# A change to a kernel

A Trainium2 kernel in raw Bass. Each change is traced through the code before it is run; then its result is given, and at the end why.

## The inputs

From the reference program:

~~~python
kernel_name = 'mk_xattn_ffn_d1_seqx_r4_acd5a2'
~~~

The reference program's inputs, by name, type and shape:

~~~text
x: float32 [16, 256, 256]
ctx_1024: float32 [16, 256, 256]
L0_xattn_Wq: float32 [256, 256]
L0_xattn_Wk: float32 [256, 256]
L0_xattn_Wv: float32 [256, 256]
L0_xattn_Wo: float32 [256, 256]
L0_ffn_gate_w: float32 [2, 256]
L0_ffn_w1: float32 [2, 256, 1024]
L0_ffn_b1: float32 [2, 1024]
L0_ffn_w2: float32 [2, 1024, 256]
L0_ffn_b2: float32 [2, 256]
L0_ffn_sw1: float32 [256, 1024]
L0_ffn_sb1: float32 [1024]
L0_ffn_sw2: float32 [1024, 256]
L0_ffn_sb2: float32 [256]
~~~

## The kernel

This version passes the check below. Parts that the changes do not touch are left out, as marked.

~~~python
from contextlib import ExitStack
import concourse.bass as bass
from concourse import mybir
ALU = mybir.AluOpType
ACT = mybir.ActivationFunctionType
AX_X = mybir.AxisListType.X
F32 = mybir.dt.float32
F32R = mybir.dt.float32r
BF16 = mybir.dt.bfloat16
I32 = mybir.dt.int32
P = 128
BATCH, SEQ, D = 16, 256, 256
HEADS, HD = 16, 16
PAIRS = HEADS // 2
BLOCK = 64
NBLK = SEQ // BLOCK
HIDDEN = 1024
EXPERTS = 3
DC = D // P
TT = SEQ // P
HT = HIDDEN // P
UNITS = HT // 2
CHUNK = 2 * P
TILE = TT * P
YCOLS = D + 4
QUEUE = BATCH * SEQ + TILE
QROWS = 2 * QUEUE
SKIPPED = 1 << 20
FIRST_LEFT, SECOND_LEFT = BATCH, BATCH + 1
# ... lines 30 to 32 left out
HROW = 64
SLOTS3 = 3 * HD
ROWS = SLOTS3 + 2 * NBLK
DOUBLES = PAIRS * TT // 2
# ... lines 37 to 40 left out
OTHERS = ([("mT", 0), ("xT", 0), ("k", 0), ("xr", 0), ("q", 0)] + ST_JOBS
          + [("at", 0)])
# ... lines 43 to 49 stand in the diff
BANK |= {("rk", 0): 2, ("wo", 0): 2, ("v", 0): 1, ("x2T", 0): 2}
EVACUATED = {
# ... lines 52 to 58 stand in the diff
W2_PIECES = EXPERTS * HT // 2
EARLY_PIECES = 4
# ... lines 61 to 63 left out
SEMS = (
# ... lines 65 to 70 left out
    "xT_full q_full k_full v_full s_full mT_full st_full pv_done at_full wo_full x2T_full xr_full rk_full "
    "hid_full w2_done table_full "
    "proj_hi xT_hi q_hi k_hi c_hi v_copied mT_hi exp_done log_done guessed at_hi x2_hi xr_hi relu_done stage_hi table_relu "
# ... lines 74 to 84 left out
def xattn_ffn(nc, x, ctxT, wT, w1, w2, b1, b2, gate_w, ident, indicator, blocksum, headsum, places, out):
    with ExitStack() as ctx:
# ... lines 87 to 90 left out
        sem = {name: ctx.enter_context(nc.semaphore(name)) for name in SEMS}
        wp_hi, wp_lo = sb("wp_hi", [P, 4, DC, D]), sb("wp_lo", [P, 4, DC, D])
        W1 = sb("W1", [P, EXPERTS, UNITS, 2, DC, CHUNK])
        w2_hi, w2_lo = sb("w2_hi", [P, EXPERTS * HT, D]), sb("w2_lo", [P, EXPERTS * HT, D])
        id32 = sb("id32", [P, P])
# ... lines 96 to 99 left out
        bsum, hsum = sb("bsum", [P, 32]), sb("hsum", [P, NBLK, 32])
        xin, x1 = sb("xin", [P, TT, D]), sb("x1", [P, TT, D])
        xhat1, xhat2 = sb("xhat1", [P, TT, D]), sb("xhat2", [P, TT, D])
# ... lines 103 to 108 left out
        T = sb("T", [P, PAIRS, SEQ])
        qn = T[:, 0:4, :].rearrange("p (part c) t -> p part c t", part=2)
        kn = T[:, 4:8, :].rearrange("p (part c) t -> p part c t", part=2)
        QP, KP = sb("QP", [P, PAIRS, SEQ]), sb("KP", [P, PAIRS, SEQ])
# ... lines 113 to 116 left out
        Xs, Xr = sb("Xs", [P, 2, DC, SEQ]), sb("Xr", [P, 2, DC, SEQ])
# ... lines 118 to 126 left out
        count, next0, next1 = sb("count", [P, 1]), sb("next0", [P, 1]), sb("next1", [P, 1])
        which, ahead, taken = sb("which", [P, 1]), sb("ahead", [P, 1]), sb("taken", [P, 1])
        chosen = sb("chosen", [P, 4], I32)
        left = sb("left", [P, 4], I32)
        work = ps("work", [P, WORK_BANKS, 512])
        nd = ps("nd", [P, 2, 2, SEQ])
        hid, acc = ps("hid", [P, 2, 2, SEQ]), ps("acc", [P, TT, D])
        scratch_q = nc.dram_tensor("scratch_q", [2, D, SEQ], F32, kind="Internal").ap()
        scratch_k = nc.dram_tensor("scratch_k", [2, D, SEQ], F32, kind="Internal").ap()
# ... lines 136 to 153 left out
        def loaded(n):
            return sem[f"stage_loaded{SLOTS[n]}"], 16 * SLOTS[:n + 1].count(SLOTS[n])
        def by_vector(n):
            return n % 2 == 1 and n < 2 * STAGES
        def low_done(n):
            return (sem["stage_lo_dve" if by_vector(n) else "stage_lo_pool"],
                    sum(by_vector(m) == by_vector(n) for m in range(n + 1)))
        def slot_pieces(k):
            return range(EARLY_PIECES + 2 * (k - 1), EARLY_PIECES + 2 * k)
        def low_half(g, a):
            by_dve = tile_unit(BATCH - 2, 2)
            if type(g) is int and g >= by_dve:
                return sem["last_low"], 2 * (g - by_dve) + a + 1
            return sem["hl_done"], 2 * g + a + 1
# ... lines 168 to 176 stand in the diff
            return UNITS * n + u if type(n) is int and n < 2 else 2 * UNITS * (n - 1) + u
        def tile_unit(m, u):
            if type(m) is int and m >= BATCH - 1:
                return tile_unit(BATCH - 3, u) + UNITS * (m - BATCH + 4)
            if type(m) is int and m == BATCH - 2:
                return tile_unit(BATCH - 3, u) + UNITS
            return 2 * UNITS * m + UNITS + u
        block = ctx.enter_context(nc.Block())
        def spread_q(engine, half):
            for slot, part in enumerate((0, 1, 0)):
                src = scratch_q[part].rearrange("(p s d) t -> s d p t", s=2, d=HD)
                for s in range(2):
                    r, ps = HROW * s + HD * slot, slice(4 * half, 4 * half + 4)
                    engine.dma_start(QP[r:r + HD, ps, :], src[s][:, ps]).then_inc(sem[f"q_spread{half}"], 16)
        @block.sync
        def _(sp):
            def load_x(n, first=False):
                if not first:
                    sp.wait_ge(sem["ln1_done"], n)
                sp.dma_start(xin[:, :, :], x[n].rearrange("(t p) d -> p t d", p=P)).then_inc(sem["x_loaded"], 16)
# ... lines 197 to 200 left out
            def load_ctx(n, first=False):
                if not first:
                    sp.wait_ge(sem["c_lo"], n)
                sp.dma_start(ctx_in[:, :, :], ctxT[n].rearrange("(c p) t -> p c t", p=P)) \
                    .then_inc(sem["ctx_loaded"], 16)
            def bounce(n, part_done, parts, scratch, done):
                sp.wait_ge(sem[part_done], n + 1)
                sp.dma_start(scratch.rearrange("h (c p) t -> p h c t", p=P), parts).then_inc(sem[done], 16)
            def spread_k(half):
                for slot, part in enumerate((0, 0, 1)):
                    src = scratch_k[part].rearrange("(p s d) t -> s d p t", s=2, d=HD)
                    for s in range(2):
                        r, ps = HROW * s + HD * slot, slice(4 * half, 4 * half + 4)
                        sp.dma_start(KP[r:r + HD, ps, :], src[s][:, ps]).then_inc(sem[f"k_spread{half}"], 16)
# ... lines 215 to 220 left out
            def shift(n):
                sp.wait_ge(sem["m_lo"], n + 1)
                rows = HEADS * NBLK
                for t in range(TT):
                    sp.dma_start(scratch_m[:, :, P * t:P * t + P].rearrange("h r q -> r h q"),
                                 mT[rows * t:rows * t + rows, :, :]).then_inc(sem["m_bounced"], 16)
# ... lines 227 to 236 left out
            def load_w1(dst, expert, u, done="w1_loaded"):
                sp.dma_start(dst[:, u].rearrange("p h c k -> p (h c k)"), w1q[bass.ds(expert, 1), u]
                             .rearrange("o p k -> (o p) k")).then_inc(sem[f"{done}{u}"], 16)
# ... lines 240 to 247 left out
            def load_tile(m, at=0):
# ... lines 249 to 253 left out
                for u in range(UNITS):
                    if first:
                        sp.wait_ge(sem["w1_stored"], 32)
                    else:
                        sp.wait_ge(sem["hid_full"], tile_unit(m - 1, u) + 1)
# ... lines 259 to 262 left out
                if not first:
                    sp.wait_ge(sem["relu_done"], 2 * tile_unit(m - 1, UNITS - 1) + 2)
# ... lines 265 to 299 left out
            load_x(0, first=True)
            load_projection(0)
            load_ctx(0, first=True)
            sp.dma_start(id32[:, :], ident).then_inc(sem["ident_loaded"], 16)
# ... lines 304 to 307 left out
            for dst, src in ((bias1[:, :], b1), (bsum[:, :], blocksum), (hsum[:, :, :], headsum),
                             (gate[:, :, :], bass.AP(tensor=gate_w.tensor, offset=0, ap=[[0, P], [D, 2], [1, D]])),
                             (x1[:, 1, :], bass.AP(tensor=b2.tensor, offset=0, ap=[[0, P], [1, D]])),
                             (flat(mT), bass.AP(tensor=b2.tensor, offset=D, ap=[[0, P], [1, D]])),
# ... lines 312 to 317 stand in the diff
            sp.wait_ge(sem["first_k_bounced"], 16)
            for half in range(2):
# ... lines 320 to 327 stand in the diff
            iteration(1, False, False, True)
            iteration(2, True, False, True)
            iteration(3, True, True, True)
            with sp.Fori(4, BATCH - 2) as i:
                iteration(i, True, True, True)
            iteration(BATCH - 2, True, True, True, loads=False)
            row = iteration(BATCH - 1, True, True, False)
            last = BATCH - 1
            load_tile_y(last - 1, row)
            sp.wait_ge(sem["placed"], BATCH)
# ... lines 338 to 340 left out
            pad = flat(T)[:, 0:TT * YCOLS].rearrange("p (t d) -> p t d", t=TT)
            for e in range(2):
                after = sp.value_load(left[0:1, 2 + e:3 + e], min_val=0, max_val=QROWS - TILE)
                sp.dma_start(xq[bass.ds(after, TILE), :].rearrange("(t p) d -> p t d", p=P), pad[:, :, 0:D]) \
# ... lines 345 to 355 stand in the diff
            load_tile_y(last, row)
            sp.wait_ge(sem["xr_full"], SECOND_LEFT - 1)
            load_tile_x(SECOND_LEFT, rows[1])
            for m, row in zip((FIRST_LEFT, SECOND_LEFT), rows):
# ... lines 360 to 362 left out
        def _(pe):
            def claim(i, job, more=True, tile=True):
                whole = [j for j in CYCLE if BANK[j] == BANK[job] and (tile or j != ("xr", 0))]
                same = [j for j in whole if more or j not in NEXT_JOBS]
                at = same.index(job)
                before, iteration = (same[at - 1], i) if at else (whole[-1], i - 1)
# ... lines 369 to 390 stand in the diff
                transposes(bank, xhat1, "xT_full")
            def front_project(n, name, w, src_hi, src_lo, ready, bank=None, tile=True):
                bank = claim(n - 1, (name, 0), tile=tile) if bank is None else bank
                pe.wait_ge(sem[ready], n + 1)
                for o in range(DC):
                    cols = slice(P * o, P * o + P)
                    mm = split_product(bank[:, SEQ * o:SEQ * o + SEQ],
                                       [(wp_hi[:, w, c, cols], wp_lo[:, w, c, cols]) for c in range(DC)],
                                       [(src_hi[:, c, :], src_lo[:, c, :]) for c in range(DC)])
                mm.then_inc(sem[f"{name}_full"], 1)
            def front_v(n, bank=None):
                bank = claim(n - 1, ("v", 0)) if bank is None else bank
                for t in range(TT):
                    rows = slice(P * t, P * t + P)
                    mm = split_product(bank[:, D * t:D * t + D],
                                       [(c_hi[:, c, rows], c_lo[:, c, rows]) for c in range(DC)],
                                       [(wp_hi[:, 2, c, :], wp_lo[:, 2, c, :]) for c in range(DC)])
                mm.then_inc(sem["v_full"], 1)
            def scores(i, d, more=True):
# ... lines 410 to 413 left out
                else:
# ... lines 415 to 417 left out
                    elif type(i) is not int or i > 0:
                        pe.wait_ge(sem["t_done"], PAIRS * i)
# ... lines 420 to 423 left out
                for n in range(2):
                    for s in range(2):
                        rows = slice(HROW * s, HROW * s + SLOTS3)
                        mm = nc.tensor.matmul(banks[s][:, SEQ * n:SEQ * n + SEQ],
                                              R(QP[rows, 2 * g + n, P * t:P * t + P]), R(KP[rows, 2 * g + n, :]),
                                              start=True, stop=True)
                        if n == 1:
                            mm.then_inc(sem["s_full"], 1)
            def visit(i, v, more=True):
                if type(i) is int and i == 0 and v == 1:
                    pe.wait_ge(sem["max_done"], 2)
                scores(i, 2 * v, more)
                scores(i, 2 * v + 1, more)
            def maxima(i):
                bank = claim(i, ("mT", 0))
# ... lines 439 to 441 left out
            def scores_t(i, p, more):
# ... lines 443 to 445 left out
                for t in range(TT):
                    for s in range(2):
                        rows = slice(HROW * s, HROW * s + ROWS)
                        mm = nc.tensor.matmul(banks[s][:, SEQ * t:SEQ * t + SEQ], R(KP[rows, p, P * t:P * t + P]),
                                              R(QP[rows, p, :]), start=True, stop=True)
                        if t == TT - 1:
                            mm.then_inc(sem["st_full"], 1)
            def values(i, p):
                if p == 0:
                    pe.wait_ge(sem["v_copied"], i + 1)
                if p >= 2:
                    pe.wait_ge(sem["t_done"], PAIRS * i + p - 1)
                pe.wait_ge(sem["exp_done"], HEADS * i + 2 * p + 2)
                for kind in range(2):
                    for s in range(2):
                        for t in range(TT):
                            r = 32 * (2 * s + t)
                            mm = nc.tensor.matmul(nd[r:r + 32, p % 2, kind, :],
                                                  V[:, t, 2 * p + s, :] if kind == 0 else bsum[:, :],
                                                  PT[:, (2 * p + s) % 4, t, :], start=True, stop=True)
# ... lines 466 to 478 stand in the diff
                wo_hi, wo_lo = wp_hi[:, 3], wp_lo[:, 3]
                for part, weights, ready in ((a_hi, (wo_hi, wo_lo), "at_hi"), (a_lo, (wo_hi,), "at_lo")):
                    pe.wait_ge(sem[ready], i + 1)
                    for t in range(TT):
                        for c in range(DC):
                            for w in weights:
                                first = part is a_hi and t == 0 and c == 0 and w is wo_hi
                                mm = nc.tensor.matmul(bank[:, D * t:D * t + D], R(part[:, c, P * t:P * t + P]),
                                                      R(w[:, c, :]), start=first,
                                                      stop=part is a_lo and c == DC - 1, skip_group_check=True)
                mm.then_inc(sem["wo_full"], 1)
# ... lines 490 to 496 stand in the diff
            def ranks(n, bank):
                pe.wait_ge(sem["masked"], n + 1)
                nc.tensor.matmul(bank[:, 0:TT], before16[:, :], mask[:, :], start=True, stop=False,
                                 skip_group_check=True)
                nc.tensor.matmul(bank[:, 1:3], ones16[:, :], mask[:, 0:1].to_broadcast([P, 2]), start=False,
# ... lines 502 to 515 stand in the diff
                    for a in range(2):
                        if h is hh:
                            pe.wait_ge(sem["relu_done"], 2 * g + a + 1)
                        else:
                            pe.wait_ge(*low_half(g, a))
                        for w in parts:
                            row = w[:, bass.ds(first_row + 2 * u + a, 1), :]
                            for t in range(TT):
                                first = fresh and h is hh and a == 0 and t == 0 and w is w2_hi
                                mm = nc.tensor.matmul(acc[:, t, :], R(h[:, u % 2, a, P * t:P * t + P]),
                                                      R(row), start=first,
                                                      stop=u == UNITS - 1 and h is hl and a == 1,
                                                      skip_group_check=True)
# ... lines 529 to 536 stand in the diff
                        pe.wait_ge(sem["r_done"], n - 1)
                    elif type(n) is not int or n > 2:
                        pe.wait_ge(sem["r_done"], n - 2)
                    elif n > 0:
                        pe.wait_ge(sem["level_sum"], n)
                down(shared_unit(n, u), u, 0, u == 0)
            def tile_up(m, u, weights=W1[:, 1], tokens=Xr):
                if u == 0:
                    pe.wait_ge(sem["xr_lo"], m)
                if type(m) is not int or m < FIRST_LEFT:
# ... lines 547 to 549 left out
                up(tile_unit(m, u), u, weights, tokens)
            def tile_down(m, u, expert):
                if u == 0:
                    if type(m) is int and m >= BATCH - 2 and m != BATCH - 1:
                        pe.wait_ge(sem["r_done"], m - 1)
                    else:
                        pe.wait_ge(sem["y_done"], m + 2 if type(m) is not int or m < BATCH - 1 else BATCH)
# ... lines 557 to 562 left out
            def table(e):
                pe.wait_ge(sem["y_done"], e + 1)
                for h, parts, ready in ((hh, (w2_hi, w2_lo), "table_relu"), (hl, (w2_hi,), "table_lo")):
                    pe.wait_ge(sem[ready], e + 1)
                    chunks = h[:, :, :, :].rearrange("p u a (k m) -> p (u a k) m", m=P)
                    for k in range(HT):
                        for w in parts:
                            mm = nc.tensor.matmul(acc[:, e, :], R(chunks[:, k, :]), R(w[:, HT * (1 + e) + k, :]),
                                                  start=h is hh and k == 0 and w is w2_hi,
                                                  stop=h is hl and k == HT - 1, skip_group_check=True)
                mm.then_inc(sem["table_full"], 1)
            def fill(n, m, tile, p, expert):
                if tile:
                    way, u = FILLED.get(p, (None, 0))
                    if way == "up":
# ... lines 578 to 580 left out
                elif n >= 0 and p in (1, 3):
                    shared_down(n, 2 + p // 2)
            def iteration(i, shared, tile, more):
                n, m = i - 1, i - 2
                visit(i, 1, more)
                if shared:
# ... lines 587 to 601 stand in the diff
                    front_project(i + 1, "k", 1, c_hi, c_lo, "c_lo")
# ... lines 603 to 614 stand in the diff
                elif shared:
                    shared_up(n, 3)
                scores_t(i, 0, more)
                for p in range(PAIRS):
                    if more or p != 0:
                        fill(n, m, tile, p, expert)
                    if p + 1 < PAIRS:
# ... lines 622 to 625 left out
                elif shared:
# ... lines 627 to 659 left out
            visit(0, 0)
# ... lines 661 to 666 left out
            with pe.Fori(4, BATCH - 1) as i:
                iteration(i, True, True, True)
            expert = iteration(BATCH - 1, True, True, False)
# ... lines 670 to 676 stand in the diff
            shared_up(last, 0)
            tile_down(last - 1, 3, expert)
            shared_up(last, 1)
# ... lines 680 to 690 stand in the diff
            for (m, weights, tokens), after in zip(tiles, tiles[1:] + (None,)):
                tile_down(m, 0, expert)
                tile_up(m, 2, weights, tokens)
                tile_down(m, 1, expert)
                if after:
                    tile_tokens(after[0], work[:, (after[0] - last) % 2, :])
                tile_up(m, 3, weights, tokens)
# ... lines 698 to 705 left out
        def _(act):
            def high(i, full, src, dst, done, scale=1.0):
                act.wait_ge(sem[full], i + 1)
                nc.scalar.activation(R(dst), src, ACT.Copy, scale=scale).then_inc(sem[done], 1)
            def work_bank(name, shape="p (c t) -> p c t"):
                return work[:, BANK[(name, 0)], :].rearrange(shape, c=2)
# ... lines 712 to 717 left out
            def front_v(n, src_v=None):
                src_v = work_bank("v") if src_v is None else src_v
                act.wait_ge(sem["v_full"], n + 1)
                for b in range(2):
                    rows = slice(BLOCK * b, BLOCK * b + BLOCK)
# ... lines 723 to 730 left out
            def split_high(n):
                act.wait_ge(*loaded(n))
                nc.scalar.activation(R(pieces[n][1]), stage(n, pieces[n][1]), ACT.Copy).then_inc(sem["stage_hi"], 1)
            def exps(i, j):
                act.wait_ge(sem["st_full"], HEADS * i + j + 1)
                if j % 2 == 0:
                    act.wait_ge(sem["pv_done"], PAIRS * i + max(j // 2 - 1, 0))
                nc.scalar.activation(PT[:, j % 4].rearrange("p t q -> p (t q)"), work[:, BANK[("st", j)], :],
                                     ACT.Exp).then_inc(sem["exp_done"], 1)
            def guess_inverse(i, p):
                act.wait_ge(sem["pv_done"], PAIRS * i + p + 1)
                nc.scalar.activation(guess[:, p % 2], nd[:, p % 2, 1, :], ACT.Ln).then_inc(sem["log_done"], 1)
                act.wait_ge(sem["log_done"], guess_count(i, p))
                nc.scalar.activation(guess[:, p % 2], guess[:, p % 2], ACT.Exp, scale=-1.0).then_inc(sem["guessed"], 1)
            def relu(g, u, bias):
                act.wait_ge(sem["hid_full"], g + 1)
                if type(g) is not int or g >= 2:
                    act.wait_ge(*low_half(g - 2, 1))
                    act.wait_ge(sem["w2_done"], g - 1)
                for a in range(2):
                    for dst in (h32[:, u % 2, a, :], R(hh[:, u % 2, a, :])):
                        last = nc.scalar.activation(dst, hid[:, u % 2, a, :], ACT.Relu,
                                                    bias=bias[:, 2 * u + a:2 * u + a + 1])
                    last.then_inc(sem["relu_done"], 1)
            def shared_relu(n, u):
                relu(shared_unit(n, u), u, bias1[:, 0:HT])
            def tile_relu(n, u):
                if u == 0:
                    act.wait_ge(sem["bias_loaded"], 16 * n)
                relu(tile_unit(n, u), u, bsel)
# ... lines 761 to 767 stand in the diff
                cols = bias1[:, HT * (1 + e):HT * (2 + e), None].to_broadcast([P, HT, P])
                for h in (h32[:, :, :, :], R(hh[:, :, :, :])):
# ... lines 770 to 774 left out
            def splits(i, k):
                if type(i) is int and i == 0:
                    for n in slot_pieces(k):
                        split_high(n)
            def iteration(i, shared, tile, more):
                n, m = i - 1, i - 2
                if more and shared:
# ... lines 782 to 794 stand in the diff
                    front_k(i + 1)
                if tile:
                    tile_high(m, work_bank("xr"))
# ... lines 798 to 804 left out
                elif shared:
                    shared_relu(n, UNITS - 1)
                if not shared:
# ... lines 808 to 834 left out
                else:
                    tile_high(m + 1, work_bank("v"))
# ... lines 837 to 847 left out
            front_x(0, work[:, 2, :].rearrange("p (c t) -> p c t", c=2))
            front_k(0, nd[:, 1])
# ... lines 850 to 863 stand in the diff
            iteration(3, True, True, True)
            with act.Fori(4, BATCH - 1) as i:
                iteration(i, True, True, True)
            iteration(BATCH - 1, True, True, False)
# ... lines 868 to 877 stand in the diff
            for (m, bias, tokens), after in zip(tiles, tiles[1:] + (None,)):
                relu(tile_unit(m, 2), 2, bias)
                if after:
                    tile_high(after[0], work[:, (after[0] - last) % 2, :].rearrange("p (c t) -> p c t", c=2), after[2])
                relu(tile_unit(m, 3), 3, bias)
                if after:
                    for u in (0, 1):
                        relu(tile_unit(after[0], u), u, after[1])
        @block.vector
        def _(dve):
            def low(i, hi_done, src, hi, dst, done, scale=1.0):
                dve.wait_ge(sem[hi_done], i + 1)
                nc.vector.scalar_tensor_tensor(out=R(dst), in0=src, scalar=scale, in1=hi, op0=ALU.mult,
                                               op1=ALU.subtract).then_inc(sem[done], 1)
            def work_bank(name):
                return work[:, BANK[(name, 0)], :].rearrange("p (c t) -> p c t", c=2)
# ... lines 894 to 909 left out
            def norm1_stats(n):
                dve.wait_ge(sem["x_loaded"], 16 * n + 16)
                norm_stats(n, xin, 0)
            def norm1_apply(n):
                if type(n) is not int or n > 0:
                    dve.wait_ge(sem["xT_full"], n)
                norm_apply(n, xin, xhat1, 0)
# ... lines 917 to 922 left out
            def maximum(i, j):
# ... lines 924 to 926 left out
                bank = work[:, BANK["s", j], :] if d % 2 == 0 else flat(nd[:, s])
# ... lines 928 to 931 left out
            def divide(i, p):
                dve.wait_ge(sem["pv_done"], PAIRS * i + p + 1)
                if p in guessed(i):
                    n = guess_count(i, p)
                    dve.wait_ge(sem["guessed"], n)
# ... lines 937 to 941 left out
                    nc.vector.scalar_tensor_tensor(out=T[:, p, :], in0=check[:, p % 2], scalar=2.0, in1=T[:, p, :],
                                                   op0=ALU.add, op1=ALU.mult).then_inc(sem["t_done"], 1)
                    return
                nc.vector.reciprocal(T[:, p, :], nd[:, p % 2, 1, :]).then_inc(sem["inverted"], 1)
                dve.wait_ge(sem["inverted"], inverses(i, p))
                nc.vector.tensor_tensor(T[:, p, :], nd[:, p % 2, 0, :], T[:, p, :], ALU.mult) \
                    .then_inc(sem["t_done"], 1)
            def residual(i):
                dve.wait_ge(sem["wo_full"], i + 1)
                dve.wait_ge(sem["res_loaded"], 16 * i + 16)
                nc.vector.tensor_tensor(x1[:, :, :], work_bank("wo"), x1[:, :, :], ALU.add) \
                    .then_inc(sem["x1_done"], 1)
            def norm2_stats(i):
                dve.wait_ge(sem["x1_done"], i + 1)
# ... lines 956 to 962 stand in the diff
                dve.wait_ge(sem["ln2_done"], i + 1)
                for t in range(TT):
                    last = nc.vector.tensor_tensor_reduce(
                        out=PT[:, e, t, :], in0=xhat2[:, t, :], in1=gate[:, e, :], scale=1.0, scalar=0.0,
# ... lines 967 to 969 left out
            def choose(i):
                dve.wait_ge(sem["gate_step"], i + 1)
                if type(i) is not int or i > 0:
# ... lines 973 to 975 left out
            def rank_tokens(n):
                dve.wait_ge(sem["rk_full"], n + 1)
                if type(n) is not int or n > 0:
                    dve.wait_ge(sem["placed"], n)
                bank = work[:, BANK["rk", 0], :]
# ... lines 981 to 987 stand in the diff
                dve.wait_ge(sem["w2_done"], shared_unit(n, UNITS - 1) + 1)
                if type(n) is not int or n > 0:
                    dve.wait_ge(sem["y_queued"], 32 * n)
                nc.vector.tensor_tensor(yp[:, :, 0:D], acc[:, :, :], x1[:, :, :], ALU.add)
                nc.vector.tensor_scalar(yp[:, :, D:D + 1].bitcast(I32), ids[:, :, None], float(-QUEUE), None,
                                        ALU.add).then_inc(sem["y_done"], 1)
            def move_ids(n):
                dve.wait_ge(sem["placed"], n + 1)
                nc.vector.tensor_scalar(ids[:, :], ids[:, :], float(SEQ), None, ALU.add) \
                    .then_inc(sem["ids_moved"], 1)
            def finish_tile(n):
                dve.wait_ge(sem["w2_done"], tile_unit(n, UNITS - 1) + 1)
# ... lines 1000 to 1002 left out
            def last_low(g, u):
                for a in range(2):
                    dve.wait_ge(sem["relu_done"], 2 * g + a + 1)
                    nc.vector.tensor_tensor(R(hl[:, u % 2, a]), h32[:, u % 2, a], hh[:, u % 2, a],
                                            ALU.subtract).then_inc(sem["last_low"], 1)
# ... lines 1008 to 1011 left out
            def level_low(e):
                rows = slice(32, 64)
# ... lines 1014 to 1020 left out
            def splits(i, k):
                if type(i) is int and i == 0:
# ... lines 1023 to 1025 left out
            def iteration(i, shared, tile, more):
                n, m = i - 1, i - 2
                norm1 = more and (type(i) is not int or i + 2 < BATCH)
                for v in range(1, VISITS):
                    for j in range(4 * v, 4 * v + 4):
                        maximum(i, j)
                    splits(i, v + 1)
                    if shared and v == 1:
# ... lines 1034 to 1043 stand in the diff
                    front_xT(i + 1)
                    front_k(i + 1)
# ... lines 1046 to 1055 stand in the diff
                    if p == 5:
                        splits(i, 8)
# ... lines 1058 to 1061 left out
                    if shared and not tile and p == 4:
                        finish_shared(n)
                splits(i, 9)
                if norm1:
                    norm1_stats(i + 2)
                low(i, "at_hi", work_bank("at"), a_hi[:, :, :], a_lo[:, :, :], "at_lo")
# ... lines 1068 to 1098 left out
            norm1_stats(0)
            norm1_apply(0)
            projection_low(0)
            projection_low(1)
            front_xT(0, work[:, 2, :].rearrange("p (c t) -> p c t", c=2))
# ... lines 1104 to 1109 left out
            nc.vector.tensor_copy(R(KP[:, :, :]), x1[:, 0, None, :].to_broadcast([P, PAIRS, SEQ])) \
                .then_inc(sem["consts_made"], 1)
            projection_low(3)
            nc.vector.tensor_copy(before16[:, :], xt[:, 0, 0:P])
            nc.vector.tensor_tensor(bias2[:, :], bias2[:, :], x1[:, 1, :], ALU.add).then_inc(sem["bias_summed"], 1)
# ... lines 1115 to 1123 stand in the diff
            iteration(0, False, False, True)
            iteration(1, True, False, True)
            iteration(2, True, False, True)
            iteration(3, True, True, True)
            with dve.Fori(4, BATCH - 2) as i:
                iteration(i, True, True, True)
            iteration(BATCH - 2, True, True, True)
            iteration(BATCH - 1, True, True, False)
            last = BATCH - 1
            rank_tokens(last)
            dve.wait_ge(sem["at_full"], BATCH)
            pad = flat(T)[:, 0:TT * YCOLS].rearrange("p (t d) -> p t d", t=TT)
            nc.vector.memset(pad[:, :, 0:D], 0.0)
            nc.vector.memset(pad[:, :, D:YCOLS].bitcast(I32), SKIPPED).then_inc(sem["pad_made"], 1)
            last_low(tile_unit(last - 1, 2), 2)
            last_low(tile_unit(last - 1, 3), 3)
            last_low(shared_unit(last, 0), 0)
# ... lines 1141 to 1148 stand in the diff
                last_low(tile_unit(m, 1), 1)
                last_low(tile_unit(m, 2), 2)
                if tokens is not None:
                    tile_low(m + 1, work[:, (m + 1 - last) % 2, :].rearrange("p (c t) -> p c t", c=2), tokens)
                last_low(tile_unit(m, 3), 3)
                if tokens is not None:
                    last_low(tile_unit(m + 1, 0), 0)
                finish_tile(m)
        @block.gpsimd
        def _(pool):
            def apart(site):
# ... lines 1160 to 1164 left out
            def reciprocal_deviation(i, which):
                pool.wait_ge(sem[f"ln{which + 1}_step"], 2 * i + 2)
                nc.gpsimd.tensor_tensor(veps[:, which, :], mv[:, which, :, 1], eps[:, :], ALU.add) \
                    .then_inc(sem[f"veps{which + 1}_done"], 1)
                pool.wait_ge(sem[f"veps{which + 1}_done"], i + 1)
                nc.gpsimd.tensor_tensor(rstd[:, which, :], veps[:, which, :], power[:, :], ALU.pow) \
                    .then_inc(sem[f"rstd{which + 1}_done"], 1)
            def hidden_low(g, u):
                for a in range(2):
                    pool.wait_ge(sem["relu_done"], 2 * g + a + 1)
# ... lines 1175 to 1180 left out
            def place(n, choosing=True, at=0):
# ... lines 1182 to 1184 left out
                pool.wait_ge(sem["ranked"], n + 1)
# ... lines 1186 to 1225 left out
            def queue_x(n):
                pool.wait_ge(sem["ln2_done"], n + 1)
                apart(5)
                for t in range(TT):
                    pool.indirect_dma_start(out=xq, out_offset=bass.IndirectOffsetOnAxis(ap=pos[:, t:t + 1], axis=0),
                                            in_=xhat2[:, t, :], in_offset=None).then_inc(sem["x_queued"], 16)
# ... lines 1232 to 1237 left out
            def send_out(n):
# ... lines 1239 to 1242 left out
                for t in range(TT):
                    rows = yt[:, t, D:D + 1].bitcast(I32)
# ... lines 1245 to 1263 left out
            def shared_hidden(n, u):
                hidden_low(shared_unit(n, u), u)
            def tile_hidden(n, u):
                hidden_low(tile_unit(n, u), u)
            def splits(i, k):
                if type(i) is int and i == 0:
                    for n in slot_pieces(k):
                        split_and_load(n)
            def iteration(i, shared, tile, more):
                n, m = i - 1, i - 2
                norm1 = more and (type(i) is not int or i + 2 < BATCH)
                splits(i, 1)
                if shared:
                    shared_hidden(n, 0)
                    shared_hidden(n, 1)
                splits(i, 2)
# ... lines 1280 to 1286 stand in the diff
                    splits(i, k)
                if shared:
# ... lines 1289 to 1293 left out
                if shared:
                    if not more:
                        pool.wait_ge(sem["shift_spread"], 32 * (i + 1))
                    place(n, choosing=type(i) is not int or i > 1)
# ... lines 1298 to 1316 left out
            reciprocal_deviation(0, 0)
# ... lines 1318 to 1323 left out
            nc.gpsimd.memset(count[:, :], float(QUEUE)).then_inc(sem["zeroed"], 1)
# ... lines 1325 to 1327 left out
            pool.wait_ge(sem["zeroed"], 9)
            for r in (0, 32):
# ... lines 1330 to 1335 stand in the diff
            iteration(1, True, False, True)
            iteration(2, True, False, True)
            iteration(3, True, True, True)
            with pool.Fori(4, BATCH - 2) as i:
                iteration(i, True, True, True)
            iteration(BATCH - 2, True, True, True)
            iteration(BATCH - 1, True, True, False)
            last = BATCH - 1
# ... lines 1344 to 1347 left out
            nc.gpsimd.tensor_copy(left[:, 0:1], next0[:, :])
            nc.gpsimd.tensor_copy(left[:, 1:2], next1[:, :])
            nc.gpsimd.tensor_scalar(left[:, 2:3], count[:, :], -1.0, float(BATCH * SEQ + QUEUE), ALU.mult, ALU.add)
            nc.gpsimd.tensor_copy(left[:, 3:4], count[:, :]).then_inc(sem["left_made"], 1)
# ... lines 1352 to 1406 left out
~~~

## The check

Each version is built for the chip and then run in the instruction-level simulator with its race detector on. The run must end, and the outputs must be finite and agree with the reference within bounds. A version can fail by a data race, a semaphore race, a deadlock, NaN or inf, wrong values, a read of memory that it has not written, or a refusal by the build. The simulator fills memory that was never written with NaN and refuses most reads of bytes that still belong to an earlier tile.

## Change 1, to the kernel above

~~~diff
--- before.py
+++ after.py
@@ -43,7 +43,7 @@
 LATE = S_JOBS[:2] + [("wo", 0), ("v", 0), ("x2T", 0)]
 FILLED = {0: ("up", 1), 2: ("down", 0), 4: ("up", 2)}
 CYCLE = [("rk", 0)] + S_JOBS[2:] + OTHERS + LATE
-GUESSED_EARLY, GUESSED = (1, 3, 5, 7), (2, 3, 6, 7)
+GUESSED_EARLY, GUESSED = (1, 3, 5, 7), (2, 5, 7)
 WORK_BANKS = 3
 BANK = {job: job[1] % 2 for job in S_JOBS}
 BANK |= {job: (n + WORK_BANKS - 1) % WORK_BANKS for n, job in enumerate(OTHERS)}
@@ -52,7 +52,7 @@
     "s": ("max_done", PAIRS * TT), "mT": ("m_lo", 1),
     "xT": ("xT_lo", 1), "k": ("k_lo", 1), "q": ("q_lo", 1), "v": ("v_copied", 1),
     "st": ("exp_done", HEADS), "at": ("at_lo", 1), "wo": ("x1_done", 1),
-    "x2T": ("x2_lo", 1), "xr": ("xr_lo", 1), "rk": ("ranked", 1),
+    "x2T": ("x2_lo", DC), "xr": ("xr_lo", 1), "rk": ("ranked", 1),
 }
 PROJ_ORDER = (1, 0, 2, 3)
 W1_PIECES = EXPERTS * DC * HIDDEN // 512
@@ -168,9 +168,15 @@
         def guessed(i):
             return GUESSED_EARLY if type(i) is int and i < 3 else GUESSED
         def guess_count(i, p):
-            return len(GUESSED) * i + guessed(i).index(p) + 1
+            done = guessed(i).index(p) + 1
+            if type(i) is int and i < 3:
+                return len(GUESSED_EARLY) * i + done
+            return len(GUESSED) * i + 3 * (len(GUESSED_EARLY) - len(GUESSED)) + done
         def inverses(i, p):
-            return (PAIRS - len(GUESSED)) * i + p + 1 - sum(q <= p for q in guessed(i))
+            done = p + 1 - sum(q <= p for q in guessed(i))
+            if type(i) is int and i < 3:
+                return (PAIRS - len(GUESSED_EARLY)) * i + done
+            return (PAIRS - len(GUESSED)) * i + done - 3 * (len(GUESSED_EARLY) - len(GUESSED))
         def shared_unit(n, u):
             if type(n) is int and n == BATCH - 1:
                 return tile_unit(BATCH - 2, u) + UNITS
@@ -312,6 +318,8 @@
                              (bias2[:, :], bass.AP(tensor=b2.tensor, offset=2 * D, ap=[[0, P], [1, D]])),
                              (ids[:, :], places[:, 0:TT]), (xt[:, 0, 0:P], places[:, TT:TT + P])):
                 sp.dma_start(dst, src).then_inc(sem["consts_loaded"], 16)
+            load_x(1)
+            load_ctx(1)
             bounce(0, "k_lo", kn, scratch_k, "first_k_bounced")
             bounce(0, "q_lo", qn, scratch_q, "first_q_bounced")
             sp.wait_ge(sem["consts_made"], 1)
@@ -320,8 +328,6 @@
                 spread_k(half)
             sp.wait_ge(sem["consts_read"], 1)
             load_residual(0, first=True)
-            load_ctx(1)
-            load_x(1)
             iteration(0, False, False, True)
             store_w1(0)
             store_w1(1)
@@ -345,11 +351,11 @@
                     .then_inc(sem["padded"], 16)
                 sp.dma_start(yq[bass.ds(after, TILE), :].rearrange("(t p) d -> p t d", p=P), pad) \
                     .then_inc(sem["padded"], 16)
+            rows = [sp.value_load(left[0:1, e:e + 1], min_val=0, max_val=QROWS - TILE) for e in range(2)]
             for u in range(UNITS):
                 sp.wait_ge(sem["hid_full"], shared_unit(last, u) + 1)
                 load_w1(W1[:, 0], 0, u, "w1_again")
             sp.wait_ge(sem["padded"], 64)
-            rows = [sp.value_load(left[0:1, e:e + 1], min_val=0, max_val=QROWS - TILE) for e in range(2)]
             sp.wait_ge(sem["xr_full"], FIRST_LEFT - 1)
             load_tile_x(FIRST_LEFT, rows[0])
             sp.wait_ge(sem["y_queued"], 32 * BATCH)
@@ -369,22 +375,25 @@
                 name, count = EVACUATED[before[0]]
                 n = iteration + 1 if before in NEXT_JOBS else iteration
                 n = n - {"rk": 1, "xr": 3}.get(before[0], 0)
-                value = n * count + before[1] + 1
+                value = n * count + (count if before[0] == "x2T" else before[1] + 1)
                 if type(value) is not int or value > 0:
                     pe.wait_ge(sem[name], value)
                 return work[:, BANK[job], :]
-            def split_product(dst, stat, mov):
+            def split_product(dst, stat, mov, second=None):
                 steps = [(s, m) for c in range(len(stat)) for s, m in
                          ((stat[c][0], mov[c][0]), (stat[c][0], mov[c][1]), (stat[c][1], mov[c][0]))]
                 for n, (s, m) in enumerate(steps):
+                    if second and n == len(steps) // 2:
+                        pe.wait_ge(*second)
                     mm = nc.tensor.matmul(dst, R(s), R(m), start=n == 0, stop=n == len(steps) - 1)
                 return mm
-            def transposes(bank, src, done):
+            def transposes(bank, src, done, by_chunk=False):
                 for c in range(DC):
                     for t in range(TT):
                         mm = nc.tensor.transpose(bank[:, SEQ * c + P * t:SEQ * c + P * t + P],
                                                  src[:, t, P * c:P * c + P], id32[:, :])
-                mm.then_inc(sem[done], 1)
+                    if by_chunk or c == DC - 1:
+                        mm.then_inc(sem[done], 1)
             def front_xT(n, bank=None):
                 bank = claim(n - 1, ("xT", 0)) if bank is None else bank
                 pe.wait_ge(sem["ln1_done"], n + 1)
@@ -466,13 +475,13 @@
                 mm.then_inc(sem["pv_done"], 1)
             def attention_out(i, more):
                 bank = claim(i, ("at", 0), more).rearrange("p (c t) -> p c t", c=DC)
-                pe.wait_ge(sem["t_done"], PAIRS * (i + 1))
-                pairs = T[:, :, :].rearrange("p (c q) t -> p q c t", c=DC)
-                for r in range(NBLK):
-                    queries = slice(BLOCK * r, BLOCK * r + BLOCK)
-                    for q in range(4):
-                        mm = nc.tensor.matmul(bank[32 * q:32 * q + 32, :, queries], hsum[:, r, :],
-                                              pairs[:, q, :, queries], start=True, stop=True)
+                for c in range(DC):
+                    pe.wait_ge(sem["t_done"], PAIRS * i + 4 * c + 4)
+                    for r in range(NBLK):
+                        queries = slice(BLOCK * r, BLOCK * r + BLOCK)
+                        for q in range(4):
+                            mm = nc.tensor.matmul(bank[32 * q:32 * q + 32, c, queries], hsum[:, r, :],
+                                                  T[:, 4 * c + q, queries], start=True, stop=True)
                 mm.then_inc(sem["at_full"], 1)
             def project_out(i, more):
                 bank = claim(i, ("wo", 0), more)
@@ -490,7 +499,7 @@
             def prep_tokens(i, more):
                 bank = claim(i, ("x2T", 0), more)
                 pe.wait_ge(sem["ln2_done"], i + 1)
-                transposes(bank, xhat2, "x2T_full")
+                transposes(bank, xhat2, "x2T_full", by_chunk=True)
             def tile_tokens(n, bank):
                 pe.wait_ge(sem["tile_x_loaded"], 16 * n)
                 transposes(bank, xt, "xr_full")
@@ -502,14 +511,15 @@
                                  stop=False, skip_group_check=True)
                 nc.tensor.matmul(bank[:, 2:3], ones16[:, :], mask[:, 1:2], start=False, stop=True,
                                  skip_group_check=True).then_inc(sem["rk_full"], 1)
-            def up(g, u, weights, tokens):
+            def up(g, u, weights, tokens, second=None):
                 if type(g) is not int or g >= 2:
                     pe.wait_ge(sem["relu_done"], 2 * (g - 1))
                 for a in range(2):
                     cols = slice(P * a, P * a + P)
                     mm = split_product(hid[:, u % 2, a, :],
                                        [(weights[:, u, 0, c, cols], weights[:, u, 1, c, cols]) for c in range(DC)],
-                                       [(tokens[:, 0, c, :], tokens[:, 1, c, :]) for c in range(DC)])
+                                       [(tokens[:, 0, c, :], tokens[:, 1, c, :]) for c in range(DC)],
+                                       second if a == 0 else None)
                 mm.then_inc(sem["hid_full"], 1)
             def down(g, u, first_row, fresh):
                 for h, parts in ((hh, (w2_hi, w2_lo)), (hl, (w2_hi,))):
@@ -529,8 +539,8 @@
                 mm.then_inc(sem["w2_done"], 1)
             def shared_up(n, u):
                 if u == 0:
-                    pe.wait_ge(sem["x2_lo"], n + 1)
-                up(shared_unit(n, u), u, W1[:, 0], Xs)
+                    pe.wait_ge(sem["x2_lo"], DC * n + 1)
+                up(shared_unit(n, u), u, W1[:, 0], Xs, (sem["x2_lo"], DC * n + DC) if u == 0 else None)
             def shared_down(n, u):
                 if u == 0:
                     if type(n) is int and n == BATCH - 1:
@@ -587,15 +597,15 @@
                     shared_up(n, 0)
                     shared_up(n, 1)
                     ranks(n, claim(i, ("rk", 0), tile=tile))
-                    shared_down(n, 0)
                 visit(i, 2, more)
                 if shared:
+                    shared_down(n, 0)
                     shared_up(n, 2)
+                visit(i, 3, more)
+                if shared:
                     shared_down(n, 1)
-                visit(i, 3, more)
                 if tile:
                     shared_up(n, 3)
-                    shared_down(n, 2)
                 maxima(i)
                 if more:
                     front_xT(i + 1)
@@ -603,12 +613,13 @@
                 if tile:
                     tile_tokens(m, claim(i, ("xr", 0), more))
                     expert = pe.value_load(chosen[0:1, 1:2], min_val=0, max_val=1)
-                    shared_down(n, 3)
+                    shared_down(n, 2)
                 else:
                     expert = None
                 if more:
                     front_project(i + 1, "q", 0, a_hi, a_lo, "xT_lo", tile=tile)
                 if tile:
+                    shared_down(n, 3)
                     tile_up(m, 0)
                     if not more:
                         tile_up(m, 1)
@@ -670,7 +681,7 @@
             last = BATCH - 1
             tile_up(last - 1, 2)
             tile_down(last - 1, 1, expert)
-            pe.wait_ge(sem["x2_lo"], BATCH)
+            pe.wait_ge(sem["x2_lo"], DC * BATCH)
             ranks(last, work[:, 2, :])
             tile_up(last - 1, 3)
             tile_down(last - 1, 2, expert)
@@ -680,11 +691,11 @@
             shared_down(last, 0)
             shared_up(last, 2)
             shared_down(last, 1)
-            tile_tokens(last, work[:, 0, :])
             shared_up(last, 3)
             shared_down(last, 2)
+            tile_tokens(last, work[:, 0, :])
+            shared_down(last, 3)
             tile_up(last, 0)
-            shared_down(last, 3)
             tile_up(last, 1)
             expert = pe.value_load(chosen[0:1, 3:4], min_val=0, max_val=1)
             tiles = ((last, W1[:, 1], Xr), (FIRST_LEFT, W1[:, 0], Xs), (SECOND_LEFT, W1[:, 2], Xr))
@@ -761,7 +772,8 @@
             def tile_high(n, src, tokens=Xr):
                 high(n - 1, "xr_full", src, tokens[:, 0], "xr_hi")
             def tokens_high(i):
-                high(i, "x2T_full", work_bank("x2T"), Xs[:, 0], "x2_hi")
+                for c in range(DC):
+                    high(DC * i + c, "x2T_full", work_bank("x2T")[:, c], Xs[:, 0, c], "x2_hi")
             def table_relu(e):
                 act.wait_ge(sem["w2_done"], UNITS * (e + 1))
                 act.wait_ge(sem["hl_done"], 2 * UNITS * (e + 1))
@@ -782,13 +794,15 @@
                     context_high(i + 1)
                 for u in range(UNITS):
                     splits(i, u + 1)
-                    if tile or shared and u < UNITS - 1:
+                    if shared and u < UNITS - 1:
                         shared_relu(n, u)
                     if type(i) is int and i in (2, 3) and u == 1:
                         level_high(i - 2)
                 if more and not shared:
                     context_high(i + 1)
                 high(i, "mT_full", work[:, BANK[("mT", 0)], 0:P], mT[:, 0, :], "mT_hi")
+                if tile:
+                    shared_relu(n, UNITS - 1)
                 splits(i, 5)
                 if more:
                     front_x(i + 1)
@@ -850,14 +864,14 @@
             front_q(0, nd[:, 0])
             projection_high(2)
             projection_high(3)
+            for n in range(EARLY_PIECES):
+                split_high(n)
             act.wait_ge(sem["first_q_bounced"], 16)
             act.wait_ge(sem["consts_made"], 1)
             for half in range(2):
                 spread_q(act, half)
             act.wait_ge(sem["zeroed"], 11)
             front_v(0, acc[:, :, :])
-            for n in range(EARLY_PIECES):
-                split_high(n)
             iteration(0, False, False, True)
             iteration(1, True, False, True)
             iteration(2, True, False, True)
@@ -868,10 +882,9 @@
             last = BATCH - 1
             tile_relu(last - 1, 2)
             tile_relu(last - 1, 3)
-            for u in range(UNITS - 1):
+            for u in range(UNITS):
                 shared_relu(last, u)
             tile_high(last, work[:, 0, :].rearrange("p (c t) -> p c t", c=2))
-            shared_relu(last, UNITS - 1)
             tile_relu(last, 0)
             tile_relu(last, 1)
             tiles = ((last, bsel, Xr), (FIRST_LEFT, bias1[:, HT:2 * HT], Xs), (SECOND_LEFT, bias1[:, 2 * HT:3 * HT], Xr))
@@ -956,7 +969,7 @@
                 norm_stats(i, x1, 1)
             def norm2_apply(i):
                 if type(i) is not int or i > 0:
-                    dve.wait_ge(sem["x2T_full"], i)
+                    dve.wait_ge(sem["x2T_full"], DC * i)
                     dve.wait_ge(sem["x_queued"], 32 * i)
                 norm_apply(i, x1, xhat2, 1)
             def gate_scores(i, e):
@@ -981,7 +994,8 @@
                 nc.vector.tensor_scalar(rank[:, :], bank[:, 0:TT], count[:, 0:1], None, ALU.add)
                 nc.vector.tensor_tensor(count[:, :], bank[:, 2:3], count[:, :], ALU.add).then_inc(sem["ranked"], 1)
             def shared_low(i):
-                low(i, "x2_hi", work_bank("x2T"), Xs[:, 0], Xs[:, 1], "x2_lo")
+                for c in range(DC):
+                    low(DC * i + c, "x2_hi", work_bank("x2T")[:, c], Xs[:, 0, c], Xs[:, 1, c], "x2_lo")
             def tile_low(n, src, tokens=Xr):
                 low(n - 1, "xr_hi", src, tokens[:, 0], tokens[:, 1], "xr_lo")
             def finish_shared(n):
@@ -1034,10 +1048,6 @@
                         rank_tokens(n)
                     if type(i) is int and i in (2, 3) and v == 1:
                         level_low(i - 2)
-                    if not shared and v == 1:
-                        norm1_stats(1)
-                    if not shared and v == 2:
-                        norm1_apply(1)
                 low(i, "mT_hi", work[:, BANK[("mT", 0)], 0:P], mT[:, 0, :], mT[:, 1, :], "m_lo")
                 splits(i, 5)
                 if more:
@@ -1046,10 +1056,10 @@
                 if tile:
                     tile_low(m, work_bank("xr"))
                 splits(i, 6)
-                if tile:
-                    finish_shared(n)
                 if more:
                     front_q(i + 1)
+                if tile:
+                    finish_shared(n)
                 for p in range(PAIRS):
                     if p == 2:
                         splits(i, 7)
@@ -1115,9 +1125,11 @@
             dve.wait_ge(sem["bias_summed"], 1)
             nc.vector.tensor_tensor(bias2[:, :], bias2[:, :], flat(mT), ALU.add) \
                 .then_inc(sem["consts_read"], 1)
+            norm1_stats(1)
             for n in range(EARLY_PIECES):
                 if by_vector(n):
                     split_low(n)
+            norm1_apply(1)
             for j in range(4):
                 maximum(0, j)
             splits(0, 1)
@@ -1141,8 +1153,8 @@
             finish_tile(last - 1)
             last_low(shared_unit(last, 1), 1)
             last_low(shared_unit(last, 2), 2)
+            last_low(shared_unit(last, 3), 3)
             tile_low(last, work[:, 0, :].rearrange("p (c t) -> p c t", c=2))
-            last_low(shared_unit(last, 3), 3)
             last_low(tile_unit(last, 0), 0)
             finish_shared(last)
             for m, tokens in ((last, Xs), (FIRST_LEFT, Xr), (SECOND_LEFT, None)):
@@ -1280,7 +1292,6 @@
                 if not shared:
                     splits(i, 3)
                     splits(i, 4)
-                    reciprocal_deviation(1, 0)
                 if more:
                     context_low(i + 1)
                 for k in range(3 if shared else 5, 11):
@@ -1330,6 +1341,7 @@
                 nc.gpsimd.memset(level_row[r:r + 1, :], 1.0).then_inc(sem["zeroed"], 1)
             for n in range(LATE_STAGES + 2, STAGES):
                 load(n)
+            reciprocal_deviation(1, 0)
             for n in range(EARLY_PIECES):
                 split_and_load(n)
             iteration(0, False, False, True)
~~~

### Trace

1. Hunks in order.
 - `GUESSED` goes from four to three members. `EVACUATED["x2T"]` becomes count `DC`. `guess_count` and `inverses` are rebased.
 - SP: `load_x(1)`, `load_ctx(1)` move ahead of the bounces, and `rows` is read earlier.
 - PE: `claim` value for x2T; `split_product` gains a mid wait; `transposes` gains `by_chunk`; `attention_out` waits per half of T; `prep_tokens` signals per chunk; `up` and `shared_up` wait per chunk; the downs move; the tail is reordered.
 - ACT: `tokens_high` per chunk, fourth shared relu moved, early splits moved, tail reordered.
 - DVE: `norm2_apply` count, `shared_low` per chunk, `norm1_stats(1)`/`norm1_apply(1)` moved to the prelude, `finish_shared` after `front_q`, tail order.
 - Pool: `reciprocal_deviation(1, 0)` moves to the prelude.

2. Guess counts. Early iterations 0..2 produce 4 each, so 12. At i=3, p=2: 3*3 + 3*1 + 1 = 13. At i=4: 12 + 3 + 1 = 16, after 15. `inverses`: early 4*3 = 12; at i=3, p=0: 5*3 + 1 - 3 = 13; at i=4: 20 + 1 - 3 = 18, after 12 + 5 = 17. Both are continuous.

3. Are pairs 5 and 7, both in `guess[:, 1]`, ordered? The ACT write for 7 follows `pv_done` 8i+8. The matmuls for p=7 wait `t_done >= PAIRS*i + 6`, so divide 5 has ended. For 2 and the next iteration the same wait chain holds. Which ACT lines call `guess_inverse` is left out.

4. Prelude loads. `load_x(1)` waits `ln1_done` 1, given by `norm1_apply(0)`; `load_ctx(1)` waits `c_lo` 1. Neither producer appears to need the K or Q bounce, which comes after. `norm1_stats(1)` waits `x_loaded` 32, Pool then makes `rstd`, and `norm1_apply(1)` waits `xT_full` 1 before overwriting `xhat1`. Between them DVE does `split_low` for pieces 1 and 3, fed by ACT's early `split_high`, which now runs before ACT's spread waits. Pool's `load(n)` body is left out, so its waits cannot be confirmed; no cycle is visible in printed lines. Iteration 0 goes on to `norm1_stats(2)`, and the two removed calls belonged to `not shared`, that is i=0 only.

5. `rows` moves after the reads of `left[0:1, 2+e]`, whose data come from the same group that ends with `left_made`. Columns 0 and 1 are written ahead of that group's last instruction, and the earlier value loads already sit above. The wait itself is left out.

6. `attention_out`. For i=0, c=0 waits `t_done` 4 and reads T pairs 0..3; c=1 waits 8 and reads 4..7. The old view `(c q)` gives index 4c+q, so the data are equal. The output is `[32, 64]` and the rhs `[P, 64]`, the same size. The only increment is after both c, so the reader of the `at` bank starts after PE is done with it.

7. PE moves. `relu(g)` waits `w2_done >= g-1`. For u=2 it needs down 0; PE now issues down 0, then up 2. For u=3 it needs down 1, which precedes up 3. Down 2 needs relu 2 only. ACT's relu 3 is now after `mT_hi`; PE issues up 3, then `maxima`, which does not need relu 3. `tile_up(m, 0)` needs relu of shared unit 2 at least, already ahead on ACT. Down 3 follows the q product; DVE takes `front_q`, then `finish_shared`. No circle there. In the tail, PE does up 3, down 2, tokens, down 3; ACT does relu 3, then `tile_high`; DVE does `last_low` 3, then `tile_low`. The orders agree.

8. x2T semaphore values. For i=0 PE adds 2 to `x2T_full`; ACT waits 1 and 2; each `high` adds 1 to `x2_hi`; DVE waits 1 and 2 and adds to `x2_lo`. `shared_up(n, 0)` waits 2n+1 and, at step 3 of 6, 2n+2. Steps 0..2 use chunk 0, steps 3..5 chunk 1. With i=15 the final values are 32, matching `DC * BATCH`. `claim` after x2T waits n*2+2, the full evacuation. `norm2_apply(i)` waits 2i, all transposes of i-1. The counts are right.

9. What about the PSUM bank while the chunks are in flight? `work` is `[P, WORK_BANKS, 512]` fp32, so `work[:, 2, :]` is 2048 bytes per partition: exactly one bank. `BANK[("x2T", 0)]` is 2. In `transposes` chunk c is written at `SEQ * c + P * t`: chunk 0 in columns 0..255, chunk 1 in 256..511, one bank, all four quadrants.
 - PE issues (c0,t0), (c0,t1) with +1, then (c1,t0), (c1,t1) with +1, with no wait between them.
 - ACT at i=0: `high(DC*i + 0, "x2T_full", work_bank("x2T")[:, 0], ...)` waits for 1 only, then reads columns 0..255 of bank 2.
 - Nothing orders that read with the two c=1 transposes writing columns 256..511 of the same bank in the same partitions.

 The bytes are disjoint, but the Trainium skill's PSUM page states that a TensorE write and a ScalarE read in one bank × quadrant at once collide even at disjoint columns, without arbitration, and asks for guarding by bank rather than address. Before the change the single increment came after the fourth transpose.

10. Is there a second pair? ACT's c=0 finishes and adds `x2_hi`; DVE's `low` for c=0 waits 1 and reads `work_bank("x2T")[:, 0]`, while ACT proceeds to c=1 and reads `[:, 1]` of bank 2 after `x2T_full` 2. No wait holds either for the other, so ScalarE-read and VectorE-read share a bank. The same page counts this as a collision too. It repeats each iteration.

11. Could an unseen wait close it? PE's loop is printed whole and contains none, and `high` is printed whole, with one wait at i+1. DVE's `low` likewise. Left-out lines cannot put a wait between the two chunks inside these helpers.

12. Weighing. The counts for guesses, chunks and moved downs close. The bank conflict on `work[:, 2]` in `prep_tokens`/`tokens_high` at iteration 0 is unordered on every schedule, and the ACT/DVE pair adds a second. The remaining doubt is whether the detector compares banks or only bytes; by bytes the version would look clean. The forecast is a PSUM bank conflict reported as a data race.

Verdict before the run: it fails with a data race (chance of passing: 27 in 100).

### Result

The version failed with a data race.

~~~text
PsumBankConflict: PSUM bank conflict (core 0): Activation READ(work) and the earlier PE WRITE(work) both use PSUM bank 2, partitions 0-31, and nothing orders them: the earlier instruction is PE instruction #265 and engine Activation is only synchronized with PE instructions through #263.
Prior Instruction I-1276 :  PE Matmult out=[dt.float32@work_set+1408:[[1536, 128], [1, 128]]] in=[dt.float32@id32_set:[[128, 128], [1, 128]], dt.float32@xhat2_set+384:[[512, 128], [1, 128]]] start_tensor_calc=True stop_tensor_calc=True is_transpose=True tile_size=(128, 128) tile_position=(0, 0)  update:S[x2T_full]++1
Current Instruction I-5137 : ACT Activation wait:S[x2T_full]>=1 out=[dt.float32r@Xs_set:[[1024, 128], [1, 256]]] in=[dt.float32@work_set+1024:[[1536, 128], [1, 256]], 0, 1, 0] func=ActivationFunctionType.Copy  update:S[x2_hi]++1
~~~

## Trying a fix

Steps 9 and 10 found it. PE instruction #265 is the transpose at `work_set+1408`; Activation's chunk 0 read at `work_set+1024`, bank 2, waits `x2T_full` >= 1 and knows PE only through #263. Both readers need a whole-bank wait, ACT on `x2T_full` and DVE on `x2_hi`.

~~~diff
--- before.py
+++ after.py
@@ -773,4 +773,5 @@
                 high(n - 1, "xr_full", src, tokens[:, 0], "xr_hi")
             def tokens_high(i):
+                act.wait_ge(sem["x2T_full"], DC * i + DC)
                 for c in range(DC):
                     high(DC * i + c, "x2T_full", work_bank("x2T")[:, c], Xs[:, 0, c], "x2_hi")
@@ -995,4 +996,5 @@
                 nc.vector.tensor_tensor(count[:, :], bank[:, 2:3], count[:, :], ALU.add).then_inc(sem["ranked"], 1)
             def shared_low(i):
+                dve.wait_ge(sem["x2_hi"], DC * i + DC)
                 for c in range(DC):
                     low(DC * i + c, "x2_hi", work_bank("x2T")[:, c], Xs[:, 0, c], Xs[:, 1, c], "x2_lo")
~~~

ACT now starts after all four transposes, and DVE after both ACT reads, so bank 2 passes from PE to ACT to DVE. No counts change, and `x2_lo` still releases `shared_up` by chunk. ACT's two copies need nothing from DVE's lows, so the waits add no circle. The remaining risk is a second fault in the moved downs, guesses or prelude, partly behind left-out lines; their printed counts close, which favours a pass. Chance of passing: 80 in 100.

The patched version passed the check.

The pass confirms the patch, though the patched version was not run on a chip. It cures the fault: bank 2 now has one user at a time, and `x2_lo` still counts by chunk. It gives up the overlap of ACT's chunk 0 read with the chunk 1 transposes, and of the two readers. A single increment in `transposes`, with counts adjusted, would have ordered PE before both readers, but not the two readers against each other; DVE would still need to wait for both ACT reads. No run tested the `x2_hi` wait alone.

## Why change 1 failed

The rule that decides the case comes from the Trainium skill's PSUM page, and the message applies it: two engines must be ordered per bank and quadrant, not per address. Before the change, the single increment of `x2T_full` came after the last transpose, and DVE's `low` waited for the `x2_hi` of one ACT read over both chunks.

A chip would be exposed too: the page measures PE write against ScalarE read at disjoint columns as a `PSUM_COLLISION` with wrong read data. This kernel on a chip: not run.

The trace in hindsight. The forecast was right, and step 9 decided it. Step 12's doubt, whether the detector compares banks or only bytes, is settled: it compares banks. The ACT/DVE pair of step 10 was not reported, since the run stopped at the first conflict. It follows from the code, and the patched version orders it by waiting for `DC * i + DC` on `x2_hi`. Step 4 assumed that pieces 1 and 3 are `by_vector`, which needs the unprinted `STAGES`, and left Pool's `load(n)` open. Step 3 rested on unseen calls of `guess_inverse` and step 5 on an unseen wait. Step 7 was wrong that down 2 needs relu 2 only: `down` also waits for `low_half(g, a)` before it uses `hl`. In the loop that low half itself comes after relu 2, and neither relu 2 nor Pool's work ahead of the low half needs down 2, so the missed wait closes no circle. The patched version keeps those edits and passed.

To carry over. When one completion signal is split into per-chunk signals so that a reader starts earlier, check whether the chunk still being written shares a PSUM bank and quadrant with the chunk being read, and check the same for two reader engines working on successive chunks.
